# A change to a kernel

A Trainium2 kernel in raw Bass. Each change is traced through the code before it is run; then its result is given, and at the end why.

## The inputs

From the reference program:

~~~python
kernel_name = 'mk_seq_postln_d1_jaxref_r8_66d5f3'
~~~

The reference program's inputs, by name, type and shape:

~~~text
L0_attn_x: float32 [2, 2048, 128]
L0_attn_ln_gamma: float32 [128]
L0_attn_ln_beta: float32 [128]
L0_attn_in_proj_w: float32 [512, 128]
L0_attn_conv_w: float32 [256, 1, 4]
L0_attn_conv_b: float32 [256]
L0_attn_x_proj_w: float32 [96, 256]
L0_attn_dt_proj_w: float32 [256, 64]
L0_attn_dt_proj_b: float32 [256]
L0_attn_A_log: float32 [256, 16]
L0_attn_D: float32 [256]
L0_attn_out_proj_w: float32 [128, 256]
L0_ffn_Wg: float32 [128, 8]
L0_ffn_bg: float32 [8]
L0_ffn_W1: float32 [8, 128, 512]
L0_ffn_b1: float32 [8, 512]
L0_ffn_W2: float32 [8, 512, 128]
L0_ffn_b2: float32 [8, 128]
~~~

## The kernel

This version passes the check below. Parts that the changes do not touch are left out, as marked.

~~~python
from contextlib import ExitStack
import concourse.bass as bass
from concourse import mybir
ALU = mybir.AluOpType
ACT = mybir.ActivationFunctionType
BF16 = mybir.dt.bfloat16
F32 = mybir.dt.float32
U32 = mybir.dt.uint32
AX_X = mybir.AxisListType.X
P = 128
B, L, D = 2, 2048, 128
DI, N, RANK, TAPS = 256, 16, 64, 4
E, H = 8, 512
T = 512
UNITS = B * L // T
TT = T // P
HALVES = DI // P
CH = P // N
ORDER = (0, 2, 1, 3)
QUADS = 8
STEPS = 4 * QUADS
HK = H // P
XP = RANK + 2 * N
NTOK = B * L
MAXT = 2 * NTOK // P + E - 1
ROOM = NTOK // P
REGION = ROOM + 1
ROWS = 2 * NTOK + 2 * E * P
WIDE = 132
K_PARTS = {"base": E, "thresholds": ROOM, "numbers": MAXT, "lane": E, "one8": E, "idc": TT, "spare": 2 * E, "fold": 4 * 32}
K_AT = {}
CONSTS = 0
# ... lines 33 to 35 left out
def fill_order():
    order = [(w, 0) for w in ("T", "u0", "u1", "x", "dt0", "dt1", "c")] + [(w, 1) for w in ("T", "u0", "u1", "z0", "z1")]
    order += [("x", 1), ("dt0", 1), ("dt1", 1), ("T", 2), ("c", 1)] + [(w, 2) for w in ("u0", "u1", "z0", "z1", "x")]
    for j in range(1, UNITS):
        late, early = j + 1 < UNITS, j + 2 < UNITS
        order += [(w, j + 1) for w in ("dt0", "dt1", "c") if late]
        order += [("ranks", j - 2)] if j >= 2 else []
        order += [(w, j + 2) for w in ("T", "u0") if early]
        order += [("out", j - 1)]
        order += [(w, j + 2) for w in ("u1", "z0", "z1") if early]
        order += [("xn", j - 1), ("logits", j - 1)]
        order += [("x", j + 2)] if early else []
    last = UNITS - 1
    return order + [("ranks", last - 1), ("out", last), ("xn", last), ("logits", last), ("ranks", last)]
FILLS = fill_order()
KEPT_BUSY = {3: (4, "dt1", 1), 15: (3, "out", -1), 19: (6, "u1", 2), 23: (3, "z0", 2), 25: (4, "xn", -1), 27: (6, "xn", -1)}
DRAINED_BY_DVE = {(w, u) for w in ("out", "logits", "ranks") for u in range(UNITS)} | {("T", 1), ("u0", 1)}
def fill_of(u, what):
    return FILLS.index((what, u))
def drains_up_to(f):
    by_dve = FILLS[f] in DRAINED_BY_DVE
    return by_dve, sum((w in DRAINED_BY_DVE) == by_dve for w in FILLS[:f + 1])
def mamba_moe(nc, consts, bcsel, du_d, xs, results, x, ln_gamma, ln_beta, in_proj_w, conv_w, conv_b, x_proj_w,
              dt_proj_w, dt_proj_b, A_log, Dskip, out_proj_w, Wg, bg, W1, b1, W2, b2, out):
    with ExitStack() as ctx:
        def sb(name, shape, dt=F32):
            return ctx.enter_context(nc.sbuf_tensor(name, shape, dt))
        def sem(name):
            return ctx.enter_context(nc.semaphore(name))
        def index(entry, engine, most):
            return nc.values_load(entry, engines=(engine,), min_val=0, max_val=most,
                                  skip_runtime_bounds_check_because="the tables are made on the chip within these bounds")
        def after(eng, semaphore, value):
            if value > 0:
                eng.wait_ge(semaphore, value)
        ident = sb("ident", [P, P])
# ... lines 72 to 95 left out
        def const(name):
            return kc[:, K_AT[name][0]:K_AT[name][1]]
# ... lines 98 to 101 left out
        xin = [sb(f"xin{r}", [P, TT, D]) for r in range(4)]
        bst = sb("bst", [P, TT, 6])
        mv = sb("mv", [P, TT, 2])
        minus_half = sb("minus_half", [P, TT])
# ... lines 106 to 130 left out
        wxp_raw = scratch[0:XP, 1536:1792]
        wdt_raw = scratch[:, 1792:1920].rearrange("p (h r) -> p h r", h=HALVES)
        wout_raw = scratch[:, 1920:2176]
        alog_raw = scratch[0:32, 2176:2304]
        alog_nc = scratch[0:32, 2304:2432]
        b1_raw = scratch[0:32, 2432:2560]
        yg = sb("yg", [P, HALVES, T])
        res = sb("res", [P, TT, D])
        cst = sb("cst", [P, TT, 6])
        cmv = sb("cmv", [P, TT, 2])
        cveps = sb("cveps", [P, TT])
        crstd = sb("crstd", [P, TT])
        cnmean = sb("cnmean", [P, TT])
        cnmr = sb("cnmr", [P, TT])
        xn = [sb(f"xn{b}", [P, TT, WIDE]) for b in range(B)]
        xnT = sb("xnT", [P, T])
        lg = sb("lg", [P, TT, E])
        top = sb("top", [P, TT, 8])
        topi = sb("topi", [P, TT, 8], U32)
# ... lines 150 to 200 left out
        bank = [ctx.enter_context(nc.psum_tensor(f"bank{i}", [P, 512], F32)) for i in range(8)]
# ... lines 202 to 227 left out
        s_fd = sem("front_bank_drained_by_act")
# ... lines 229 to 251 left out
        s_bu0 = sem("first_inflow_done_by_tile")
        s_bu = sem("inflow_done")
        s_sc = sem("scan_done")
        s_st = sem("state_kept")
        s_hc = sem("hc_done")
        s_y = sem("y_added")
        s_yd = sem("y_gated")
        s_cst = sem("ln1_stats")
        s_cag = sem("ln1_aggr")
        s_crs = sem("ln1_rstd")
        s_xn = sem("xn_done")
        s_top = sem("top_found")
        s_ti = sem("top_indexed")
        s_exs = sem("ex_shifted")
        s_oh = sem("one_hots")
        s_tk = sem("taken_done")
        s_gex = sem("gate_exp")
        s_es = sem("exp_sum")
        s_er = sem("exp_recip")
# ... lines 271 to 300 left out
        def tile_of(q, j):
            return 16 * (q // 4) + 4 * j + q % 4
        def drained(eng, f):
            by_dve, n = drains_up_to(f)
            eng.wait_ge(s_fv if by_dve else s_fd, n)
        block = ctx.enter_context(nc.Block())
        @block.sync
        def _(sp):
            def load_x(u):
                if u >= 4:
                    drained(sp, fill_of(u - 4, "out"))
                sp.dma_start(xin[u % 4][:], x[u % 2, bass.ds(u // 2 * T, T), :].rearrange("(t p) d -> p t d", p=P))\
                    .then_inc(s_x[u % 4], 16)
# ... lines 314 to 324 left out
            def store_du(u):
                sp.wait_ge(s_du, 2 * u + 2)
                after(sp, s_bu, QUADS * (u - 1) - 1)
                for j in range(4):
                    sp.dma_start(du_d[u % 2].rearrange("h m c (j t) -> j (m c) h t", j=4)[j],
                                 du[32 * j:32 * j + 32, :, :]).then_inc(s_duw[u % 2], 16)
            def store_second_half():
                sp.wait_ge(s_du, 2)
                for j in range(4):
                    sp.dma_start(du_d[0, 1].rearrange("m c (j t) -> j (m c) t", j=4)[j], du[32 * j:32 * j + 32, 1, :])\
                        .then_inc(s_duw[0], 16)
            def store_first_half(j):
                sp.wait_ge(s_du, 1)
                sp.dma_start(du_d[0, 0].rearrange("m c (j t) -> j (m c) t", j=4)[j], du[32 * j:32 * j + 32, 0, :])\
                    .then_inc(s_duw0[j], 16)
            def spread_first_du(j):
                sp.wait_ge(s_duw0[j], 16)
                sp.dma_start(flow[0][:, j, :], du_d[0, 0, 0, :, T * j:T * j + T].unsqueeze(0).broadcast_to([N, CH, T]))\
                    .then_inc(s_dul0[j], 16)
# ... lines 344 to 399 left out
            def load_w1(n):
                e = index(etab[0:1, n:n + 1], mybir.EngineType.SP, E - 1)
                after(sp, e_h, n - 3)
                sp.dma_start(w1r[n % 4], W1.rearrange("e d h -> (e d) h")[bass.ds(e * P, P), :]).then_inc(e_w[n % 4], 16)
            def load_tile(n):
                r = index(rtab[0:1, n:n + 1], mybir.EngineType.SP, E * REGION + E - 1)
                after(sp, e_xT, n - 7)
                after(sp, e_ob, n - 7)
                sp.dma_start(xg[:, n % 8, :], xs[bass.ds(r * P, P), :]).then_inc(e_g[n % 8], 16)
# ... lines 409 to 421 left out
            def load_sum(u):
                for k in range(2):
                    sp.dma_start(ycomb[u][:, k], results[bass.ds(NTOK * k + T * u, T), :]
                                 .rearrange("(p t) d -> p t d", p=P)).then_inc(c_in[u], 16)
            def store(u):
                sp.wait_ge(s_fin, u + 1)
                sp.dma_start(out[u % 2, bass.ds(u // 2 * T, T), :].rearrange("(p t) d -> p t d", p=P),
                             final[u % 4]).then_inc(s_out[u % 4], 16)
# ... lines 430 to 440 left out
        def _(pool):
            chain = [0]
            def link(ins):
                chain[0] += 1
                ins.then_inc(s_k, 1)
                pool.wait_ge(s_k, chain[0])
# ... lines 447 to 449 left out
            link(nc.gpsimd.memset(minus_half[:], -0.5))
            def rsqrt(ve, rs, nm, product, moments, eps, done, u):
                nc.gpsimd.tensor_scalar(ve[:], moments[:, :, 1], eps, None, ALU.add).then_inc(done, 1)
                nc.gpsimd.tensor_scalar(nm[:], moments[:, :, 0], -1.0, None, ALU.mult).then_inc(done, 1)
                pool.wait_ge(done, 4 * u + 2)
                nc.gpsimd.tensor_tensor(rs[:], ve[:], minus_half[:], ALU.pow).then_inc(done, 1)
                pool.wait_ge(done, 4 * u + 3)
                nc.gpsimd.tensor_tensor(product[:], nm[:], rs[:], ALU.mult).then_inc(done, 1)
            def front_rstd(u):
                pool.wait_ge(s_fag, u + 1)
                after(pool, s_xh, u)
                rsqrt(veps, rstd, nmean, nmr, mv, 1e-6, s_frs, u)
            def back_rstd(u):
                pool.wait_ge(s_cag, u + 1)
                after(pool, s_xn, u)
                rsqrt(cveps, crstd, cnmean, cnmr, cmv, 1e-5, s_crs, u)
            def relu_plus_exp(u):
                pool.wait_ge(s_e, u + 2)
                drained(pool, fill_of(u, "dt1"))
                nc.gpsimd.tensor_tensor(relu[:], relu[:], rest[:], ALU.add).then_inc(s_rl, 1)
            def first_relu_plus_exp():
                for h in range(HALVES):
                    pool.wait_ge(s_e, h + 1)
                    drained(pool, fill_of(0, ("dt0", "dt1")[h]))
                    ins = nc.gpsimd.tensor_tensor(relu[:, h, :], relu[:, h, :], rest[:, h, :], ALU.add)
                ins.then_inc(s_rl, 1)
            def times_c(Q, pair):
                u, q = Q // QUADS, Q % QUADS
                pool.wait_ge(s_sc, 4 * Q + 2 * pair + 2)
                after(pool, s_y, Q - 1)
                if q == 0 and pair == 0:
                    drained(pool, fill_of(u, "c"))
                two = slice(pair, 4, 2)
                nc.gpsimd.tensor_tensor(hc[:, Q % 2, two, :], hs[:, Q % 2, two, :],
                                        Crep[u % 3][:].unsqueeze(1).broadcast_to([P, 2, T]), ALU.mult).then_inc(s_hc, 1)
            def less_negative(u):
                pool.wait_ge(s_neg, u)
                nc.gpsimd.tensor_tensor(delta[u % 2][:], relu[:], rest[:], ALU.subtract).then_inc(s_dl, 2)
            def delta_u(u):
                pool.wait_ge(s_dl, 2 * u + 2)
                nc.gpsimd.tensor_tensor(du[:], delta[u % 2][:], uc[u % 3], ALU.mult).then_inc(s_du, 2)
            def shift_ex(u):
                pool.wait_ge(s_top, u + 1)
                nc.gpsimd.tensor_tensor(ex[:], top[:], top[:, :, 0:1].broadcast_to([P, TT, E]), ALU.subtract)\
                    .then_inc(s_exs, 1)
            def mask_ranks(u):
                pool.wait_ge(s_rk, u + 1)
                for k in range(2):
                    ins = nc.gpsimd.tensor_tensor(masked[:, k], oh[:, k], rank[:], ALU.mult)
                ins.then_inc(s_ma, 1)
            def places(u):
                pool.wait_ge(s_pf, u + 1)
                nc.gpsimd.tensor_copy(pos[u % 2][:], posf[:]).then_inc(s_po, 1)
            def tag_rows(u):
                pool.wait_ge(s_xn, u + 1)
                pool.wait_ge(s_er, u + 1)
                pool.wait_ge(s_ti, u + 1)
                row = xn[u % 2]
                nc.gpsimd.tensor_scalar(row[:, :, D], idc, float(T * u), None, ALU.add).then_inc(s_row, 1)
                nc.gpsimd.tensor_copy(row[:, :, D + 1], topi[:, :, 0]).then_inc(s_row, 1)
                nc.gpsimd.tensor_tensor(row[:, :, D + 2], ex[:, :, 0], erec[:], ALU.mult).then_inc(s_row, 1)
                nc.gpsimd.tensor_tensor(second[:], ex[:, :, 1], erec[:], ALU.mult).then_inc(s_row, 1)
                pool.wait_ge(s_row, 5 * u + 4)
                nc.gpsimd.tensor_tensor(row[:, :, D + 3], second[:], row[:, :, D + 2], ALU.subtract).then_inc(s_row, 1)
            def list_rows(u, n):
                if n == 0:
                    pool.wait_ge(s_po, u + 1)
                    pool.wait_ge(s_row, 5 * u + 5)
                    nc.gpsimd.tensor_tensor(carrier[:, u:u + 1], one8[:, 0:1], one8[:, 0:1], ALU.mult)
                nc.gpsimd.indirect_dma_start(
                    out=xs, out_offset=bass.IndirectOffsetOnAxis(ap=pos[u % 2][:, n:n + 1], axis=0),
                    in_=xn[u % 2][:, n % TT, :], in_offset=None).then_inc(s_scat[u % 2], 16)
            def host(j):
                late = j + 1 < UNITS
                for slot in range(2 * QUADS):
# ... lines 525 to 539 left out
                            mask_ranks(j - 2)
                        if slot == 6:
                            places(j - 2)
                            tag_rows(j - 2)
                        if slot in (11, 12, 13, 14):
                            first_row = 2 * (11, 12, 13, 14).index(slot)
                            list_rows(j - 2, first_row)
                            list_rows(j - 2, first_row + 1)
                    if slot == 8 and j >= 1:
                        back_rstd(j - 1)
            front_rstd(0)
            front_rstd(1)
            pool.wait_ge(s_zero, 8)
            for p in range(4):
                rows = sel[32 * p:32 * p + 32, p % 2, :, :].rearrange("r m (n c) -> r m n c", c=CH)
                link(nc.gpsimd.affine_select(out=rows, in_=rows, compare_op=ALU.not_equal, fill=1.0, base=0,
                                             pattern=[[-CH, 4], [0, N], [-1, CH]], channel_multiplier=1))
            link(nc.gpsimd.memset(below[:], 1.0))
            link(nc.gpsimd.affine_select(out=below[:], in_=below[:], compare_op=ALU.is_gt, fill=0.0, base=0,
                                         pattern=[[1, P]], channel_multiplier=-1))
            for b in range(B):
                link(nc.gpsimd.memset(xn[b][:], 0.0))
            link(nc.gpsimd.memset(fills[:], 0.0))
            link(nc.gpsimd.memset(fillb[:], 0.0))
            pool.wait_ge(s_w2, 64)
            nc.gpsimd.tensor_copy(fills[:, :, D], spare[:, 0:E]).then_inc(s_idle, 1)
            nc.gpsimd.tensor_copy(fills[:, :, D + 1], lane).then_inc(s_idle, 1)
            nc.gpsimd.tensor_copy(fillb[:, :, D], spare[:, E:2 * E]).then_inc(s_idle, 1)
            nc.gpsimd.tensor_copy(fillb[:, :, D + 1], lane[:, E - 1:E].broadcast_to([P, E])).then_inc(s_idle, 1)
            first_relu_plus_exp()
            for j in range(UNITS):
                host(j)
            last = UNITS - 1
            shift_ex(last - 1)
# ... lines 574 to 587 left out
            def scatter(n):
                pool.wait_ge(e_id, n + 1)
                pool.wait_ge(e_ob, n + 1)
                nc.gpsimd.tensor_tensor(carrier[:, UNITS + n:UNITS + n + 1], one8[:, 0:1], one8[:, 0:1], ALU.mult)
                nc.gpsimd.indirect_dma_start(
                    out=results, out_offset=bass.IndirectOffsetOnAxis(ap=idn[:, n % 8:n % 8 + 1], axis=0),
                    in_=ybuf[:, n % 8, :], in_offset=None).then_inc(e_sc[n % 8], 16)
            for n in range(MAXT):
                scatter(n)
            for u in range(UNITS):
                pool.wait_ge(s_fe2, 2 * u + 2)
                after(pool, s_fin, u - 3)
                nc.gpsimd.tensor_tensor(frstd[u % 4][:], fveps[u % 4][:], minus_half[:], ALU.pow).then_inc(s_fr2, 1)
                pool.wait_ge(s_fr2, 2 * u + 1)
                nc.gpsimd.tensor_tensor(fnmr[u % 4][:], fnmean[u % 4][:], frstd[u % 4][:], ALU.mult).then_inc(s_fr2, 1)
        @block.tensor
        def _(pe):
            def idle(times):
                for _ in range(times):
                    nc.tensor.matmul(bank[5][:], ones[:], idle_rhs[:])
# ... lines 608 to 628 left out
            def front_bank(u, what):
                f = fill_of(u, what)
                if f >= 2:
                    drained(pe, f - 2)
                return fbank[f % 2]
            def xhat_T(u):
                o = front_bank(u, "T")
                pe.wait_ge(s_xh, u + 1)
                for t in range(TT):
                    ins = nc.tensor.transpose(o[:, P * t:P * t + P], xhat[:, t, :], ident[:])
                ins.then_inc(s_ff, 1)
# ... lines 640 to 650 left out
            def proj_z(u, h):
                o = front_bank(u, ("z0", "z1")[h])
                nc.tensor.matmul(o[:], wzT[:, h, :], hT[u % 2][:, TAPS - 1:]).then_inc(s_ff, 1)
            def late_weights():
                pe.wait_ge(s_w, 64)
                pe.wait_ge(s_al, 1)
                for h in range(HALVES):
                    nc.tensor.transpose(bank[2][:, P * h:P * h + P], wout_raw[:, P * h:P * h + P], ident[:])
                nc.tensor.transpose(bank[3][:, 0:32], alog_nc, ident[0:32, 0:32])
                nc.tensor.transpose(bank[3][:, 32:64], b1_raw, ident[0:32, 0:32]).then_inc(s_pT, 1)
            def first_z(h):
                pe.wait_ge(s_pe, 3)
                nc.tensor.matmul(dbank[h][:], wzT[:, h, :], hT[0][:, TAPS - 1:]).then_inc(s_z0, 1)
            def proj_x(u, hs_):
                o = fbank[fill_of(u, "x") % 2]
                if 0 in hs_:
                    front_bank(u, "x")
                    if u:
                        pe.wait_ge(s_silu, u + 1)
                    else:
                        drained(pe, fill_of(0, "u0"))
                        drained(pe, fill_of(0, "u1"))
                for h in hs_:
                    ins = nc.tensor.matmul(o[0:XP, :], wxpT[:, h, :], uc[u % 3][:, h, :], start=(h == 0), stop=(h == 1))
                if 1 in hs_:
                    ins.then_inc(s_ff, 1)
            def spread_c(u):
                o = front_bank(u, "c")
                drained(pe, fill_of(u, "x"))
                nc.tensor.matmul(o[:], bcs[:, 1, :], xdbl[u % 2][:]).then_inc(s_ff, 1)
            def proj_dt(u, h):
                o = front_bank(u, ("dt0", "dt1")[h])
                drained(pe, fill_of(u, "x"))
                nc.tensor.matmul(o[:], wdtT[:, h, :], xdbl[u % 2][:]).then_inc(s_ff, 1)
            def spread_b(u):
                drained(pe, fill_of(u, "x"))
                after(pe, s_bu, QUADS * u - 1)
                nc.tensor.matmul(Brep[:], bcs[:, 0, :], xdbl[u % 2][:]).then_inc(s_br, 1)
            def spread_pair(R):
                u, r = R // (STEPS // 2), R % (STEPS // 2)
# ... lines 691 to 703 left out
            def add_states(Q):
                u, q = Q // QUADS, Q % QUADS
                pe.wait_ge(s_hc, 2 * Q + 2)
                if q % 4 == 0:
                    after(pe, s_yd, 2 * u + q // 4)
                for j in range(4):
                    ins = nc.tensor.matmul(ybank[32 * j:32 * j + 32, :], fold[:, q % 4, :], hc[:, Q % 2, j, :],
                                           start=(q % 4 == 0), stop=(q % 4 == 3))
                ins.then_inc(s_y, 1)
            def add_skip(u, h):
                nc.tensor.matmul(ybank[:], skip[:, h, :], uc[u % 3][:, h, :], start=False, stop=False)
            def out_proj(u, ts):
                mbank = fbank[fill_of(u, "out") % 2]
                if 0 in ts:
                    front_bank(u, "out")
                    pe.wait_ge(s_yd, 2 * u + 2)
                for t in ts:
                    for h in range(HALVES):
                        ins = nc.tensor.matmul(mbank[:, P * t:P * t + P], yg[:, h, P * t:P * t + P], woutT[:, h, :],
                                               start=(h == 0), stop=(h == 1))
                if TT - 1 in ts:
                    ins.then_inc(s_ff, 1)
            def xn_T(u):
                o = front_bank(u, "xn")
                pe.wait_ge(s_xn, u + 1)
                for t in range(TT):
                    ins = nc.tensor.transpose(o[:, P * t:P * t + P], xn[u % 2][:, t, 0:D], ident[:])
                ins.then_inc(s_ff, 1)
            def logits(u):
                o = front_bank(u, "logits")
                drained(pe, fill_of(u, "xn"))
                for t in range(TT):
                    ins = nc.tensor.matmul(o[:, E * t:E * t + E], xnT[:, P * t:P * t + P], wg_sb[:])
                ins.then_inc(s_ff, 1)
            def keep_busy(newest, times):
                drained(pe, newest - 1)
                for _ in range(times):
                    nc.tensor.matmul(fbank[(newest + 1) % 2][:], ones[:], idle_rhs[:])
            def ranks(u):
                o = front_bank(u, "ranks")
                pe.wait_ge(s_tk, u + 1)
                for t in range(TT + 1):
                    oo = o[:, E * t:E * t + E]
                    for s in range(t):
                        ins = nc.tensor.matmul(oo, ones[:], taken[:, s, :], start=(s == 0), stop=(t == TT and s == TT - 1))
                    if t < TT:
                        nc.tensor.matmul(oo, below[:], taken[:, t, :], start=(t == 0), stop=True)
                ins.then_inc(s_ff, 1)
            def host(j):
                late, early = j + 1 < UNITS, j + 2 < UNITS
                for g in range(STEPS):
# ... lines 755 to 785 left out
                    if g == 16:
                        out_proj(j - 1, (2, 3))
                    if early:
                        if g in (17, 18, 20, 21):
                            conv_u(j + 2, 1, ((17, 18, 20, 21).index(g),))
                        if g == 22:
                            proj_z(j + 2, 0)
                        if g == 24:
                            proj_z(j + 2, 1)
                    if g == 25:
                        xn_T(j - 1)
                    if g == 28:
                        logits(j - 1)
                    if early:
                        if g == 29:
                            proj_x(j + 2, (0,))
                        if g == 30:
                            proj_x(j + 2, (1,))
                    if late and g == 31:
                        spread_b(j + 1)
                    if early and g in KEPT_BUSY:
                        times, what, ahead = KEPT_BUSY[g]
                        keep_busy(fill_of(j + ahead, what), times)
            def first_host(g):
                if g == 2:
                    conv_u(1, 0, (0, 1, 2, 3))
                if g == 3:
                    conv_u(1, 1, (0, 1, 2, 3))
                if g == 4:
                    proj_z(1, 0)
                if g == 5:
                    proj_z(1, 1)
                if g == 8:
                    proj_x(1, (0,))
                if g == 9:
                    proj_x(1, (1,))
                if g == 10:
                    proj_dt(1, 0)
                if g == 12:
                    proj_dt(1, 1)
                if g == 13:
                    xhat_T(2)
                if g == 14:
                    spread_c(1)
                    conv_u(2, 0, (0,))
                if g in (16, 17, 18):
                    conv_u(2, 0, (g - 15,))
                if g in (20, 21, 22, 24):
                    conv_u(2, 1, ((20, 21, 22, 24).index(g),))
                if g == 21:
                    add_skip(0, 0)
                if g == 25:
                    proj_z(2, 0)
                if g == 26:
                    proj_z(2, 1)
                if g == 30:
                    proj_x(2, (0,))
                if g == 31:
                    proj_x(2, (1,))
# ... lines 845 to 870 left out
            def x_T(n):
                pe.wait_ge(e_g[n % 8], 16 * (n // 8 + 1))
                after(pe, e_xe, n - 1)
                nc.tensor.transpose(xT_bank[n % 2][:, 0:P], xg[:, n % 8, 0:D], ident[:]).then_inc(e_xT, 1)
            def hidden(n):
                pe.wait_ge(e_xe, n + 1)
                pe.wait_ge(e_w[n % 4], 16 * (n // 4 + 1))
                after(pe, e_ge, n - 1)
                for k in range(HK):
                    ins = nc.tensor.matmul(h_bank[n % 2][:, P * k:P * k + P], w1r[n % 4][:, P * k:P * k + P],
                                           xTs[:, n % 2, :])
                ins.then_inc(e_h, 1)
            def output(n, e):
                pe.wait_ge(e_ge, n + 1)
                after(pe, e_ob, n - 1)
                for k in range(HK):
                    ins = nc.tensor.matmul(o_bank[n % 2][:, 0:D], hTs[:, n % 2, k, :],
                                           w2_sb[:].rearrange("p e k d -> p (e k d)")[:, bass.ds(e * (HK * D) + k * D, D)],
                                           start=(k == 0), stop=(k == HK - 1))
                ins.then_inc(e_o, 1)
# ... lines 891 to 902 left out
        def _(act):
            def filled(u, what):
                f = fill_of(u, what)
                act.wait_ge(s_ff, f + 1)
                return fbank[f % 2]
            def xhats(u):
                act.wait_ge(s_frs, 4 * u + 4)
                after(act, s_ff, fill_of(u - 1, "T") + 1 if u else 0)
                for t in range(TT):
                    ins = nc.scalar.activation(xhat[:, t, :], xin[u % 4][:, t, :], ACT.Identity, bias=nmr[:, t:t + 1],
                                               scale=rstd[:, t:t + 1])
                ins.then_inc(s_xh, 1)
            def h_evac(u):
                o = filled(u, "T")
                if u >= 2:
                    nc.scalar.copy(hT[u % 2][:, 0:TAPS - 1], hT[u % 2][:, T:]).then_inc(s_carry, 1)
                    act.wait_ge(s_carry, u - 1)
                nc.scalar.activation(hT[u % 2][:, TAPS - 1:], o[:], ACT.Identity, bias=bet[:], scale=gam[:]).then_inc(s_fd, 1)
            def u_evac(u, h):
                o = filled(u, ("u0", "u1")[h])
                if u == 2:
                    drained(act, fill_of(1, "u0"))
                nc.scalar.activation(pre[:, 2 * h, :], o[:], ACT.Identity, bias=cb[:, h:h + 1]).then_inc(s_fd, 1)
            def z_evac(u, h):
                o = filled(u, ("z0", "z1")[h])
                nc.scalar.copy(pre[:, 2 * h + 1, :], o[:]).then_inc(s_fd, 1)
            def first_silus():
                for h in range(HALVES):
                    o = filled(0, ("u0", "u1")[h])
                    nc.scalar.activation(uc[0][:, h, :], o[:], ACT.Silu, bias=cb[:, h:h + 1]).then_inc(s_fd, 1)
                act.wait_ge(s_z0, 1)
                nc.scalar.activation(sz[0][:, 0, :], dbank[0][:], ACT.Silu)
            def last_silu():
                act.wait_ge(s_z0, 2)
                nc.scalar.activation(sz[0][:, 1, :], dbank[1][:], ACT.Silu).then_inc(s_silu, 1)
                act.wait_ge(s_k, 3)
                nc.scalar.activation(scrap[:], minus_half[:], ACT.Exp).then_inc(s_scrap, 1)
            def silus(u):
                drained(act, fill_of(u, "z1"))
                if u == 1:
                    drained(act, fill_of(1, "u0"))
                after(act, s_yd, 2 * (u - 2))
                nc.scalar.activation(gated[u % 3][:], pre[:], ACT.Silu).then_inc(s_silu, 1)
            def xdbl_evac(u):
                o = filled(u, "x")
                after(act, s_br, u - 1)
                nc.scalar.copy(xdbl[u % 2][:], o[0:XP, :]).then_inc(s_fd, 1)
            def c_evac(u):
                o = filled(u, "c")
                after(act, s_hc, 2 * QUADS * (u - 2))
                nc.scalar.copy(Crep[u % 3][:], o[:]).then_inc(s_fd, 1)
            def abs_relu(u, h):
                if h == 0:
                    after(act, s_rl, u)
                    after(act, s_dl, 2 * u)
                o = filled(u, ("dt0", "dt1")[h])
                nc.scalar.activation(rest[:, h, :], o[:], ACT.Abs, bias=dtb[:, h:h + 1]).then_inc(s_abs, 1)
                nc.scalar.activation(relu[:, h, :], o[:], ACT.Relu, bias=dtb[:, h:h + 1]).then_inc(s_fd, 1)
            def exponential(u):
                act.wait_ge(s_abs, 2 * u + 2)
                nc.scalar.activation(rest[:], rest[:], ACT.Exp, scale=-1.0).then_inc(s_e, 1)
            def one_plus(u):
                act.wait_ge(s_e, u + 2)
                if u == 1:
                    for j in range(4):
                        act.wait_ge(s_duw0[j], 16)
                after(act, s_duw[(u - 1) % 2], 64 * ((u - 1) // 2 + 1))
                nc.scalar.activation(minus_w[:], rest[:], ACT.Copy, bias=-1.0, scale=-1.0).then_inc(s_1pe, 1)
            def logarithm(u):
                act.wait_ge(s_1pe, u)
                after(act, s_dr, STEPS // 2 * (u - 1))
                nc.scalar.activation(delta[u % 2][:], minus_w[:], ACT.Ln, scale=-1.0).then_inc(s_ln, 1)
            def negative_part(u):
                act.wait_ge(s_bend, u)
                act.wait_ge(s_rl, u + 1)
                nc.scalar.activation(rest[:], delta[u % 2][:], ACT.Relu, scale=-1.0).then_inc(s_neg, 1)
            def first_softplus():
                for h in range(HALVES):
                    o = filled(0, ("dt0", "dt1")[h])
                    nc.scalar.activation(rest[:, h, :], o[:], ACT.Abs, bias=dtb[:, h:h + 1]).then_inc(s_abs, 1)
                    act.wait_ge(s_abs, h + 1)
                    nc.scalar.activation(rest[:, h, :], rest[:, h, :], ACT.Exp, scale=-1.0).then_inc(s_e, 1)
                    act.wait_ge(s_e, h + 1)
                    nc.scalar.activation(minus_w[:, h, :], rest[:, h, :], ACT.Copy, bias=-1.0, scale=-1.0).then_inc(s_1pe0, 1)
                    nc.scalar.activation(relu[:, h, :], o[:], ACT.Relu, bias=dtb[:, h:h + 1]).then_inc(s_fd, 1)
                xhats(1)
                act.wait_ge(s_pe, 7)
# ... lines 990 to 992 left out
                    nc.scalar.activation(delta[0][:, h, :], minus_w[:, h, :], ACT.Ln, scale=-1.0).then_inc(s_ln0, 1)
            def decay(G):
                u, g = G // STEPS, G % STEPS
                act.wait_ge(s_dr, G // 2 + 1)
                ch = tile_of(g // 4, ORDER[g % 4])
                nc.scalar.activation(dbank[G % 4][:], dbank[G % 4][:], ACT.Exp, scale=negA[:, ch:ch + 1]).then_inc(s_ex, 1)
            def keep(Q):
                act.wait_ge(s_sc, 4 * Q + 4)
                nc.scalar.copy(state[:, Q // QUADS % 2, Q % QUADS, :], hs[:, Q % 2, :, T - 1]).then_inc(s_st, 1)
            def xns(u):
                act.wait_ge(s_crs, 4 * u + 4)
                after(act, s_scat[u % 2], 128 * (u // 2))
                for t in range(TT):
                    ins = nc.scalar.activation(xn[u % 2][:, t, 0:D], res[:, t, :], ACT.Identity, bias=cnmr[:, t:t + 1],
                                               scale=crstd[:, t:t + 1])
                ins.then_inc(s_xn, 1)
            def xnT_evac(u):
                o = filled(u, "xn")
                nc.scalar.copy(xnT[:], o[:]).then_inc(s_fd, 1)
            def gate_exp(u):
                act.wait_ge(s_exs, u + 1)
                nc.scalar.activation(ex[:], ex[:], ACT.Exp).then_inc(s_gex, 1)
            def host(j):
                late, early = j + 1 < UNITS, j + 2 < UNITS
                for g in range(STEPS):
                    decay(STEPS * j + g)
                    if g % 4 == 2 and QUADS * j + g // 4 >= 1:
                        keep(QUADS * j + g // 4 - 1)
                    if g == 10 and j >= 2:
                        gate_exp(j - 2)
                    if g == 22 and j >= 1:
                        xns(j - 1)
                    if g == 25 and j >= 1:
                        xnT_evac(j - 1)
                    if j == 0:
                        first_host(g)
                        continue
                    if late:
                        if g == 2:
                            abs_relu(j + 1, 0)
                        if g == 3:
                            abs_relu(j + 1, 1)
# ... lines 1035 to 1060 left out
            def first_host(g):
                if g == 3:
                    u_evac(1, 1)
                if g == 5:
                    z_evac(1, 0)
                    z_evac(1, 1)
                    silus(1)
                if g == 8:
                    xhats(2)
                if g == 10:
                    xdbl_evac(1)
                if g == 11:
                    abs_relu(1, 0)
                if g == 13:
                    abs_relu(1, 1)
                    exponential(1)
                if g == 14:
                    h_evac(2)
                    one_plus(1)
                if g == 15:
                    c_evac(1)
                if g == 15:
                    logarithm(1)
                if g == 18:
                    negative_part(1)
                if g == 19:
                    u_evac(2, 0)
                if g == 24:
                    u_evac(2, 1)
                if g == 25:
                    z_evac(2, 0)
                if g == 27:
                    z_evac(2, 1)
                    silus(2)
                if g == 31:
                    xdbl_evac(2)
# ... lines 1097 to 1126 left out
            def gelu(n, e):
                act.wait_ge(e_h, n + 1)
                after(act, e_o, n - 1)
                for k in range(HK):
                    ins = nc.scalar.activation(hTs[:, n % 2, k, :], h_bank[n % 2][:, P * k:P * k + P], ACT.Gelu,
                                               bias=b1T[:, bass.ds(e * HK + k, 1)])
                ins.then_inc(e_ge, 1)
# ... lines 1134 to 1144 left out
        def _(dve):
# ... lines 1146 to 1150 left out
            def moments(st, src, mvar, s1, s2, u):
                for t in range(TT):
                    ins = nc.vector.bn_stats(st[:, t, :], src[:, t, :])
                ins.then_inc(s1, 1)
                dve.wait_ge(s1, u + 1)
                for t in range(TT):
                    ins = nc.vector.bn_aggr(mvar[:, t, :], st[:, t, :])
                ins.then_inc(s2, 1)
            def front_stats(u):
                dve.wait_ge(s_x[u % 4], 16 * (u // 4 + 1))
                after(dve, s_frs, 4 * u)
                moments(bst, xin[u % 4], mv, s_fst, s_fag, u)
# ... lines 1163 to 1189 left out
            dve.wait_ge(s_aexp, 1)
            nc.vector.tensor_scalar(negA[:], aexp[:], -1.0, None, ALU.mult).then_inc(s_negA, 1)
            def add_log(u):
                dve.wait_ge(s_ln, u)
                nc.vector.scalar_tensor_tensor(delta[u % 2][:], minus_w[:], 1.0, delta[u % 2][:], ALU.add, ALU.add)\
                    .then_inc(s_bend, 1)
            def first_delta():
                for h in range(HALVES):
                    d = delta[0][:, h, :]
                    dve.wait_ge(s_ln0, h + 1)
                    nc.vector.scalar_tensor_tensor(d, minus_w[:, h, :], 1.0, d, ALU.add, ALU.add).then_inc(s_bend0, 1)
                    dve.wait_ge(s_bend0, h + 1)
                    dve.wait_ge(s_rl, 1)
                    nc.vector.scalar_tensor_tensor(d, d, 0.0, relu[:, h, :], ALU.min, ALU.add).then_inc(s_dl, 1)
                    dve.wait_ge(s_dl, h + 1)
                    nc.vector.tensor_tensor(du[:, h, :], d, uc[0][:, h, :], ALU.mult).then_inc(s_du, 1)
            def second_h():
                f = fill_of(1, "T")
                dve.wait_ge(s_ff, f + 1)
                nc.vector.tensor_scalar(hT[1][:, TAPS - 1:], fbank[f % 2][:], gam[:], bet[:], ALU.mult, ALU.add)\
                    .then_inc(s_fv, 1)
            def second_u():
                f = fill_of(1, "u0")
                dve.wait_ge(s_ff, f + 1)
                nc.vector.tensor_scalar(pre[:, 0, :], fbank[f % 2][:], cb[:, 0:1], None, ALU.add).then_inc(s_fv, 1)
            def inflow(Q):
                u, q = Q // QUADS, Q % QUADS
                if q == 0:
                    dve.wait_ge(s_br, u + 1)
                dve.wait_ge(s_dul[Q % 3], 16 * (Q // 3 + (Q % 3 != 0)))
                nc.vector.tensor_tensor(flow[Q % 3][:], flow[Q % 3][:], Brep[:].unsqueeze(1).broadcast_to([P, 4, T]),
                                        ALU.mult).then_inc(s_bu, 1)
            def first_inflow(j):
                if j == 0:
                    dve.wait_ge(s_br, 1)
                dve.wait_ge(s_dul0[j], 16)
                nc.vector.tensor_tensor(flow[0][:, j, :], flow[0][:, j, :], Brep[:], ALU.mult).then_inc(s_bu0, 1)
                dve.wait_ge(s_bu0, ORDER.index(j) + 1)
            def scan(G):
# ... lines 1229 to 1237 left out
            def post(u, h):
                dve.wait_ge(s_y, QUADS * u + 4 * h + 4)
                if h == 0 and u >= 1:
                    dve.wait_ge(s_ff, fill_of(u - 1, "out") + 1)
                nc.vector.tensor_tensor(yg[:, h, :], ybank[:], sz[u % 3][:, h, :], ALU.mult).then_inc(s_yd, 1)
            def residual(u):
                f = fill_of(u, "out")
                dve.wait_ge(s_ff, f + 1)
                after(dve, s_xn, u)
                nc.vector.scalar_tensor_tensor(res[:].rearrange("p t d -> p (t d)"),
                                               xin[u % 4][:].rearrange("p t d -> p (t d)"), 2.0, fbank[f % 2][:],
                                               ALU.mult, ALU.add).then_inc(s_fv, 1)
            def back_stats(u):
                drained(dve, fill_of(u, "out"))
                after(dve, s_crs, 4 * u)
                moments(cst, res, cmv, s_cst, s_cag, u)
            def best_two(u):
                f = fill_of(u, "logits")
                dve.wait_ge(s_ff, f + 1)
                nc.vector.tensor_tensor(lg[:], fbank[f % 2][:, 0:TT * E].rearrange("p (t e) -> p t e", e=E),
                                        bg_rep[:].unsqueeze(1).broadcast_to([P, TT, E]), ALU.add).then_inc(s_fv, 1)
                drained(dve, f)
                after(dve, s_exs, u)
                for t in range(TT):
                    ins = nc.vector.max(top[:, t, :], lg[:, t, :])
                ins.then_inc(s_top, 1)
                dve.wait_ge(s_top, u + 1)
                after(dve, s_row, 5 * (u - 1) + 2 if u else 0)
                for t in range(TT):
                    ins = nc.vector.max_index(topi[:, t, :], top[:, t, :], lg[:, t, :])
                ins.then_inc(s_ti, 1)
            def one_hots(u):
                dve.wait_ge(s_ti, u + 1)
                after(dve, s_ma, u)
                nc.vector.tensor_tensor(oh[:], lane.unsqueeze(1).unsqueeze(1).broadcast_to([P, 2, TT, E]),
                                        topi[:, :, 0:2].rearrange("p t k -> p k t").unsqueeze(3)
                                        .broadcast_to([P, 2, TT, E]), ALU.is_equal).then_inc(s_oh, 1)
                dve.wait_ge(s_oh, u + 1)
                if u >= 1:
                    dve.wait_ge(s_ff, fill_of(u - 1, "ranks") + 1)
                nc.vector.tensor_tensor(taken[:], oh[:, 0], oh[:, 1], ALU.add).then_inc(s_tk, 1)
            def ranks(u):
                f = fill_of(u, "ranks")
                dve.wait_ge(s_ff, f + 1)
                after(dve, s_ma, u)
                counts = fbank[f % 2][:, 0:(TT + 1) * E].rearrange("p (t e) -> p t e", e=E)
                nc.vector.tensor_tensor(rank[:], counts[:, 0:TT, :], run[:].unsqueeze(1).broadcast_to([P, TT, E]),
                                        ALU.add).then_inc(s_rk, 1)
                dve.wait_ge(s_rk, u + 1)
                nc.vector.tensor_tensor(run[:], run[:], counts[:, TT, :], ALU.add).then_inc(s_fv, 1)
            def place(u):
                dve.wait_ge(s_gex, u + 1)
                nc.vector.reduce_sum(esum[:], ex[:], AX_X).then_inc(s_es, 1)
                dve.wait_ge(s_es, u + 1)
                after(dve, s_row, 5 * u)
                nc.vector.reciprocal(erec[:], esum[:]).then_inc(s_er, 1)
                dve.wait_ge(s_ma, u + 1)
                after(dve, s_po, u)
                nc.vector.reduce_sum(posf[:], masked[:].rearrange("p k t e -> p (k t) e"), AX_X).then_inc(s_pf, 1)
            def host(j):
                late = j + 1 < UNITS
                add_at = 16
                for g in range(STEPS):
# ... lines 1301 to 1309 left out
                        one_hots(j - 2)
                    if g == 6 and j >= 2:
                        ranks(j - 2)
                    if g == 7 and j >= 1:
                        post(j - 1, 1)
                    if g == 11 and j >= 2:
                        place(j - 2)
                    if g == add_at and late:
                        add_log(j + 1)
                    if g == 16 and j >= 1:
                        residual(j - 1)
                    if g == 17 and j >= 1:
                        back_stats(j - 1)
                    if g == 23:
                        post(j, 0)
                    if g == 21 and j + 3 < UNITS:
                        front_stats(j + 3)
                    if g == 29 and j >= 1:
                        best_two(j - 1)
                    if g == 30 and j == UNITS - 1:
                        one_hots(j - 1)
            dve.wait_ge(s_w2, 64)
            nc.vector.tensor_copy(run[:], base).then_inc(s_zero, 1)
            dve.wait_ge(s_zero, 9)
            first_delta()
            second_h()
            for j in range(UNITS):
                host(j)
            last = UNITS - 1
# ... lines 1339 to 1349 left out
            def plan(ins):
                planned[0] += 1
                ins.then_inc(s_plan, 1)
                dve.wait_ge(s_plan, planned[0])
# ... lines 1354 to 1369 left out
            def x_evac(n):
                dve.wait_ge(e_xT, n + 1)
                after(dve, e_h, n - 1)
                nc.vector.tensor_copy(xTs[:, n % 2, :], xT_bank[n % 2][:, 0:P]).then_inc(e_xe, 1)
            def row_facts(n):
# ... lines 1375 to 1382 left out
                nc.vector.scalar_tensor_tensor(prob[:, r], row[:, D + 3:D + 4], is_second[:, r], row[:, D + 2:D + 3],
                                               ALU.mult, ALU.add).then_inc(e_pr, 1)
                after(dve, e_sc[n % 8], 16 * (n // 8))
                nc.vector.scalar_tensor_tensor(idn[:, r], is_second[:, r], float(NTOK), row[:, D:D + 1],
                                               ALU.mult, ALU.add).then_inc(e_id, 1)
            def finish_tile(n, e):
                r = slice(n % 8, n % 8 + 1)
                dve.wait_ge(e_o, n + 1)
                nc.vector.tensor_tensor(ytmp[:, n % 2, :], o_bank[n % 2][:, 0:D], b2_rep[:, bass.ds(e * D, D)],
                                        ALU.add).then_inc(e_ot, 1)
                dve.wait_ge(e_ot, n + 1)
                dve.wait_ge(e_pr, n + 1)
# ... lines 1395 to 1409 left out
            def add_pair(u):
                dve.wait_ge(c_in[u], 32)
                after(dve, s_fin, u - 3)
                nc.vector.tensor_tensor(total[u % 4], ycomb[u][:, 0], ycomb[u][:, 1], ALU.add).then_inc(c_1, 1)
                dve.wait_ge(c_1, u + 1)
                after(dve, s_fa2, u - 1)
                for t in range(TT):
                    ins = nc.vector.bn_stats(fst[u % 2][:, t, :], total[u % 4][:, t, :])
                ins.then_inc(s_fs2, 1)
# ... lines 1419 to 1431 left out
_INS = ["L0_attn_x", "L0_attn_ln_gamma", "L0_attn_ln_beta", "L0_attn_in_proj_w", "L0_attn_conv_w", "L0_attn_conv_b",
        "L0_attn_x_proj_w", "L0_attn_dt_proj_w", "L0_attn_dt_proj_b", "L0_attn_A_log", "L0_attn_D",
        "L0_attn_out_proj_w", "L0_ffn_Wg", "L0_ffn_bg", "L0_ffn_W1", "L0_ffn_b1", "L0_ffn_W2", "L0_ffn_b2"]
def kernel(**inputs):
# ... lines 1436 to 1440 left out
    for name in _INS:
        a = np.ascontiguousarray(inputs[name])
        arrays[name] = a
        args.append(nc.dram_tensor(name, a.shape, mybir.dt.from_np(a.dtype), kind="ExternalInput").ap())
# ... lines 1445 to 1457 left out
    made = [nc.dram_tensor(n, arrays[n].shape, F32, kind="ExternalInput").ap() for n in ("consts", "bcsel")]
    du_d = nc.dram_tensor("du_d", (2, HALVES, 4, CH, 4 * T), F32, kind="Internal").ap()
    xs = nc.dram_tensor("xs", ((E * REGION + E) * P, WIDE), F32, kind="Internal").ap()
    results = nc.dram_tensor("results", (ROWS, D), F32, kind="Internal").ap()
    out = nc.dram_tensor("out", (B, L, D), F32, kind="ExternalOutput").ap()
# ... lines 1463 to 1466 left out
~~~

## The check

Each version is built for the chip and then run in the instruction-level simulator with its race detector on. The run must end, and the outputs must be finite and agree with the reference within bounds. A version can fail by a data race, a semaphore race, a deadlock, NaN or inf, wrong values, a read of memory that it has not written, or a refusal by the build. The simulator fills memory that was never written with NaN and refuses most reads of bytes that still belong to an earlier tile. The race detector takes semaphore waits and drains, with what follows from them, as order. Queue order serves between TensorE's matmuls and transposes, except in the row-tile case below; on another engine it does not order a compute instruction's write after an earlier compute instruction's read, whatever the distance. It also counts as data races, when nothing orders them, two engines on one PSUM bank and 32-partition quadrant, reads included; two matmuls from different row tiles of one tiling mode into one bank and quadrant; and two Pool instructions in which different Q7 cores both read or both write the same 16 partitions, the cores being counted from each operand's start partition. A wait on an engine's compute instruction covers its earlier compute instructions. Most reads of SBUF or PSUM bytes last written under another tensor's name are refused, padding included.

## Change 1, to the kernel above

~~~diff
--- before.py
+++ after.py
@@ -48,8 +48,8 @@
     last = UNITS - 1
     return order + [("ranks", last - 1), ("out", last), ("xn", last), ("logits", last), ("ranks", last)]
 FILLS = fill_order()
-KEPT_BUSY = {3: (4, "dt1", 1), 15: (3, "out", -1), 19: (6, "u1", 2), 23: (3, "z0", 2), 25: (4, "xn", -1), 27: (6, "xn", -1)}
-DRAINED_BY_DVE = {(w, u) for w in ("out", "logits", "ranks") for u in range(UNITS)} | {("T", 1), ("u0", 1)}
+KEPT_BUSY = {3: (4, "dt1", 1), 15: (3, "out", -1), 19: (6, "u1", 2), 23: (3, "z0", 2), 26: (4, "xn", -1), 28: (4, "xn", -1)}
+DRAINED_BY_DVE = {(w, u) for w in ("logits", "ranks") for u in range(UNITS)} | {("out", UNITS - 1)} | {("T", 1), ("u0", 1)}
 def fill_of(u, what):
     return FILLS.index((what, u))
 def drains_up_to(f):
@@ -137,6 +137,10 @@
         yg = sb("yg", [P, HALVES, T])
         res = sb("res", [P, TT, D])
         cst = sb("cst", [P, TT, 6])
+        twice = sb("twice", [P, P])
+        sums = sb("sums", [P, TT])
+        squares = sb("squares", [P, TT])
+        square = sb("square", [P, TT, D])
         cmv = sb("cmv", [P, TT, 2])
         cveps = sb("cveps", [P, TT])
         crstd = sb("crstd", [P, TT])
@@ -258,6 +262,10 @@
         s_yd = sem("y_gated")
         s_cst = sem("ln1_stats")
         s_cag = sem("ln1_aggr")
+        s_tw = sem("two_on_the_diagonal")
+        s_sum = sem("ln1_sums")
+        s_nm = sem("ln1_minus_mean")
+        s_sq = sem("ln1_squares")
         s_crs = sem("ln1_rstd")
         s_xn = sem("xn_done")
         s_top = sem("top_found")
@@ -460,9 +468,21 @@
                 after(pool, s_xh, u)
                 rsqrt(veps, rstd, nmean, nmr, mv, 1e-6, s_frs, u)
             def back_rstd(u):
-                pool.wait_ge(s_cag, u + 1)
+                pool.wait_ge(s_cag, 1)
                 after(pool, s_xn, u)
                 rsqrt(cveps, crstd, cnmean, cnmr, cmv, 1e-5, s_crs, u)
+            def back_mean(u):
+                pool.wait_ge(s_sum, u + 1)
+                after(pool, s_xn, u)
+                nc.gpsimd.tensor_scalar(cnmean[:], sums[:], -1.0 / D, None, ALU.mult).then_inc(s_nm, 1)
+            def back_spread(u):
+                pool.wait_ge(s_sq, u + 1)
+                pool.wait_ge(s_nm, u + 1)
+                nc.gpsimd.tensor_scalar(cveps[:], squares[:], 1.0 / D, 1e-5, ALU.mult, ALU.add).then_inc(s_crs, 2)
+                pool.wait_ge(s_crs, 4 * u + 2)
+                nc.gpsimd.tensor_tensor(crstd[:], cveps[:], minus_half[:], ALU.pow).then_inc(s_crs, 1)
+                pool.wait_ge(s_crs, 4 * u + 3)
+                nc.gpsimd.tensor_tensor(cnmr[:], cnmean[:], crstd[:], ALU.mult).then_inc(s_crs, 1)
             def relu_plus_exp(u):
                 pool.wait_ge(s_e, u + 2)
                 drained(pool, fill_of(u, "dt1"))
@@ -546,7 +566,9 @@
                             list_rows(j - 2, first_row)
                             list_rows(j - 2, first_row + 1)
                     if slot == 8 and j >= 1:
-                        back_rstd(j - 1)
+                        back_mean(j - 1)
+                    if slot == 10 and j >= 1:
+                        back_spread(j - 1)
             front_rstd(0)
             front_rstd(1)
             pool.wait_ge(s_zero, 8)
@@ -561,6 +583,7 @@
                 link(nc.gpsimd.memset(xn[b][:], 0.0))
             link(nc.gpsimd.memset(fills[:], 0.0))
             link(nc.gpsimd.memset(fillb[:], 0.0))
+            nc.gpsimd.tensor_tensor(twice[:], ident[:], ident[:], ALU.add).then_inc(s_tw, 1)
             pool.wait_ge(s_w2, 64)
             nc.gpsimd.tensor_copy(fills[:, :, D], spare[:, 0:E]).then_inc(s_idle, 1)
             nc.gpsimd.tensor_copy(fills[:, :, D + 1], lane).then_inc(s_idle, 1)
@@ -720,7 +743,10 @@
                 for t in ts:
                     for h in range(HALVES):
                         ins = nc.tensor.matmul(mbank[:, P * t:P * t + P], yg[:, h, P * t:P * t + P], woutT[:, h, :],
-                                               start=(h == 0), stop=(h == 1))
+                                               start=(h == 0), stop=(h == 1 and u == UNITS - 1))
+                    if u < UNITS - 1:
+                        pe.wait_ge(s_tw, 1)
+                        ins = nc.tensor.matmul(mbank[:, P * t:P * t + P], twice[:], xin[u % 4][:, t, :], start=False, stop=True)
                 if TT - 1 in ts:
                     ins.then_inc(s_ff, 1)
             def xn_T(u):
@@ -792,14 +818,13 @@
                             proj_z(j + 2, 0)
                         if g == 24:
                             proj_z(j + 2, 1)
-                    if g == 25:
+                    if g == 26:
                         xn_T(j - 1)
-                    if g == 28:
+                    if g == 29:
                         logits(j - 1)
                     if early:
-                        if g == 29:
+                        if g == 30:
                             proj_x(j + 2, (0,))
-                        if g == 30:
                             proj_x(j + 2, (1,))
                     if late and g == 31:
                         spread_b(j + 1)
@@ -999,6 +1024,24 @@
             def keep(Q):
                 act.wait_ge(s_sc, 4 * Q + 4)
                 nc.scalar.copy(state[:, Q // QUADS % 2, Q % QUADS, :], hs[:, Q % 2, :, T - 1]).then_inc(s_st, 1)
+            def residual(u, ts):
+                if ts[0] == 0:
+                    after(act, s_xn, u)
+                    after(act, s_nm, u)
+                o = filled(u, "out")
+                for t in ts:
+                    ins = nc.scalar.activation(res[:, t, :], o[:, P * t:P * t + P], ACT.Identity, accum_out=sums[:, t:t + 1])
+                if TT - 1 in ts:
+                    ins.then_inc(s_fd, 1)
+            def deviations(u, ts):
+                if ts[0] == 0:
+                    act.wait_ge(s_nm, u + 1)
+                    after(act, s_crs, 4 * u)
+                for t in ts:
+                    ins = nc.scalar.activation(square[:, t, :], res[:, t, :], ACT.Square, bias=cnmean[:, t:t + 1],
+                                               accum_out=squares[:, t:t + 1])
+                if TT - 1 in ts:
+                    ins.then_inc(s_sq, 1)
             def xns(u):
                 act.wait_ge(s_crs, 4 * u + 4)
                 after(act, s_scat[u % 2], 128 * (u // 2))
@@ -1020,9 +1063,13 @@
                         keep(QUADS * j + g // 4 - 1)
                     if g == 10 and j >= 2:
                         gate_exp(j - 2)
-                    if g == 22 and j >= 1:
+                    if g in (17, 18) and j >= 1:
+                        residual(j - 1, ((0, 1), (2, 3))[g - 17])
+                    if g in (19, 20) and j >= 1:
+                        deviations(j - 1, ((0, 1), (2, 3))[g - 19])
+                    if g == 24 and j >= 1:
                         xns(j - 1)
-                    if g == 25 and j >= 1:
+                    if g == 27 and j >= 1:
                         xnT_evac(j - 1)
                     if j == 0:
                         first_host(g)
@@ -1250,7 +1297,7 @@
             def back_stats(u):
                 drained(dve, fill_of(u, "out"))
                 after(dve, s_crs, 4 * u)
-                moments(cst, res, cmv, s_cst, s_cag, u)
+                moments(cst, res, cmv, s_cst, s_cag, 0)
             def best_two(u):
                 f = fill_of(u, "logits")
                 dve.wait_ge(s_ff, f + 1)
@@ -1316,17 +1363,13 @@
                         place(j - 2)
                     if g == add_at and late:
                         add_log(j + 1)
-                    if g == 16 and j >= 1:
-                        residual(j - 1)
-                    if g == 17 and j >= 1:
-                        back_stats(j - 1)
                     if g == 23:
                         post(j, 0)
                     if g == 21 and j + 3 < UNITS:
                         front_stats(j + 3)
-                    if g == 29 and j >= 1:
+                    if g == 30 and j >= 1:
                         best_two(j - 1)
-                    if g == 30 and j == UNITS - 1:
+                    if g == 31 and j == UNITS - 1:
                         one_hots(j - 1)
             dve.wait_ge(s_w2, 64)
             nc.vector.tensor_copy(run[:], base).then_inc(s_zero, 1)
~~~

### Trace

**Step 1. The hunks.**
- `KEPT_BUSY`: slots 25/27 become 26/28, with 4 matmuls at 28. `DRAINED_BY_DVE`: `("out", u)` moves to ACT's count `s_fd` for u = 0..6, and `("out", 7)` stays on `s_fv`.
- New SBUF: `twice` [128,128], `sums` and `squares` [128,4], `square` [128,4,128].
- New semaphores: `s_tw`, `s_sum`, `s_nm`, `s_sq`.
- Pool: `back_rstd` waits `s_cag` 1; new `back_mean` (slot 8) and `back_spread` (slot 10); `twice` is made after `fillb`.
- PE: `out_proj` adds a `twice` × `xin` matmul for u < 7; `xn_T`, `logits` and `proj_x` shift to 26, 29 and 30.
- ACT: new `residual` (g 17, 18) and `deviations` (g 19, 20); `xns` moves to 24, `xnT_evac` to 27.
- DVE: `back_stats` passes 0; the in-loop `residual` and `back_stats` calls go; `best_two` moves to 30, `one_hots` to 31.

**Step 2. Counts of the drains.** UNITS = 4096/512 = 8. `drains_up_to` counts fills of one engine in `FILLS` order, so ACT must drain `out` of j-1 after `u0` of j+2 and before `u1` of j+2. ACT's `residual` puts its `s_fd` increment on the t = 3 instruction at g = 18. Where `u_evac` sits for j ≥ 1 is in left-out lines of ACT's `host`, so that place cannot be read here. `load_x(u)` waits `drained(sp, fill_of(u - 4, "out"))`, now on `s_fd`. That ACT instruction ran after `s_ff` of the `out` fill, hence after PE's read of `xin`, so a reload into `xin[u % 4]` is ordered behind the new reader.

**Step 3. `twice`.** The Pool `tensor_tensor` has both inputs `ident` and output `twice`, all SBUF, which Pool may use. Does Pool have `ident` by then? The writer stands in left-out lines. ACT's `act.wait_ge(s_k, 3)` before it reads `minus_half` fits two linked Pool instructions ahead of that memset, which suggests Pool builds `ident`, but this is not printed. The increment `then_inc(s_tw, 1)` meets `pe.wait_ge(s_tw, 1)` once and for good.

**Step 4. The third matmul of `out_proj`.** For each t, h = 0 has `start`, h = 1 accumulates, then `twice` with `start=False`. The Trainium skill's PSUM page says `first_mm` clears the bank's bits over the written quadrants but not its data. Groups t = 0..3 are finished one after another, so the clear at t = 1 harms nothing at t = 0. The product is `twice.T @ xin[:, t, :]`, 2·x for token 128t + p, matching `yg[:, h, P * t:P * t + P]`. For u = 7 the addition is skipped, and DVE's `residual(7)` still multiplies by 2.0. Values agree. `xin` reached PE's view through `s_x`, DVE statistics, Pool `s_frs`, ACT `s_xh` and `xhat_T`.

**Step 5. The last unit's statistics.** With u = 0 passed, `moments` waits `s_cst` ≥ 1 and increments `s_cag` to 1, the only increment now. `back_rstd` waits 1. Its `rsqrt` waits 4·7 + 2 = 30 on `s_crs`, and `back_spread` adds 2 + 1 + 1 = 4 for each of u = 0..6, giving 28 before it. These counts match, provided `back_spread` runs.

**Step 6. The mean chain, first trip, j = 1, u = 0.** ACT at g = 17: `after(act, s_xn, 0)` and `after(act, s_nm, 0)` emit nothing. `filled(0, "out")` waits `s_ff`, and two Identity activations write `res` and `sums[:, 0:1]`, `sums[:, 1:2]`. At g = 18 t = 2 and 3 follow, and the last one does `ins.then_inc(s_fd, 1)`.

Pool at slot 8: `back_mean(0)` begins with `pool.wait_ge(s_sum, u + 1)`, that is `s_sum` ≥ 1.

Who raises `s_sum`? The name is created by this diff as `s_sum = sem("ln1_sums")`. The diff's other line with it is the wait itself. `residual` increments `s_fd` only; `deviations` increments `s_sq`; `back_mean` increments `s_nm`; `back_spread` increments `s_crs`; `out_proj` increments `s_ff`. Could a left-out line do it? Those lines are unchanged by the diff, and the name did not exist before it. So `s_sum` stays 0.

**Step 7. What follows from it.** The Pool queue stops at j = 1, slot 8. The guard is `if slot == 8 and j >= 1`, which is taken at j = 1 whatever the data. `s_nm` therefore stays 0. ACT at g = 19 runs `act.wait_ge(s_nm, u + 1)` = 1 and stops in `deviations(0, (0, 1))`. Decays of later steps sit behind it on ACT, so `s_ex` stops, and the scans behind it starve along with `s_sc`. Pool's own `times_c` for later slots is also behind its wait. PE's `add_states` then lacks `s_hc`. No other engine supplies `s_sum`, so nothing releases the chain.

**Step 8. Could anything fail earlier?** Up to that point the new accesses are `twice`, the extra matmuls and ACT's `residual(0)`.
- `residual(0)` reads the `out` bank after `s_ff`, so no PE write meets it. The next fill of that bank waits `drained(f - 2)`, which is `s_fd`.
- `keep_busy` at g = 15 waits for the fill before `out` and writes `fbank[(newest + 1) % 2]`, the other bank from `out`, so it does not touch the sums being built.
- `res` and `sums` have no earlier reader at u = 0, and `sums` columns are all written before any possible read.
- ACT reading PSUM and writing fp32 SBUF is legal, and the Trainium skill's ScalarE page gives an ACTIVATE an accumulator output. `Square` is among its functions.
- Added SBUF is 512 + 16 + 16 + 2048 = 2592 bytes per partition; the full total cannot be formed from the printed lines.

**Step 9. The other reuses, had the chain run.** `cnmean` is rewritten after `s_xn` reaches u, which covers `deviations(u - 1)` and `xns(u - 1)` on ACT. `sums` is rewritten after `s_nm` reaches u. `squares` and `square` are rewritten after `s_crs` reaches 4u. `res` read by `deviations` follows `s_nm`, meant to follow `s_sum`. The shifted slots are consistent: `logits` at 29 waits `drained(xn)`, supplied at ACT g = 27, and `best_two` at 30 follows. Only the missing increment breaks the chain.

**Step 10. Weighing.** The unraised `s_sum` is met on every schedule in the second unit's host loop. The unseen `u_evac` slots could at most add a doubt about drain order, and the space total is open but growth is small. The forecast is a hang: Pool waits for `s_sum`, ACT waits for `s_nm`, and the run should not end.

Verdict before the run: it deadlocks (chance of passing: 3 in 100).

### Result

The version deadlocked.

~~~text
DeadlockException: Deadlock detected!
simulate(): machine quiescent with 44 timeline(s) still parked — deadlock:
  core 0 I-12039: parked on SemWait { wait: SyncWait { sync_type: semaphore, id: 159, ant_name: Some("decay_done"), wait_mode: sem_ge_imm, wait_value: Some(53), wait_reg: None }, receive_overhead_ns: 11 }
  core 0 I-145: parked on SemWait { wait: SyncWait { sync_type: semaphore, id: 143, ant_name: Some("du_halves_done"), wait_mode: sem_ge_imm, wait_value: Some(6), wait_reg: None }, receive_overhead_ns: 0 }
  core 0 I-2229: parked on SemWait { wait: SyncWait { sync_type: semaphore, id: 170, ant_name: Some("ln1_sums"), wait_mode: sem_ge_imm, wait_value: Some(1), wait_reg: None }, receive_overhead_ns: 35 }
  core 0 I-3882: parked on SemWait { wait: SyncWait { sync_type: semaphore, id: 127, ant_name: Some("front_bank_drained_by_act"), wait_mode: sem_ge_imm, wait_value: Some(27), wait_reg: None }, receive_overhead_ns: 29 }
[cut]
~~~

## Trying a fix

Step 6 found it, and step 7 its spread: I-2229 is parked on `ln1_sums` at 1, and I-12039 on `decay_done` at 53. `back_mean` needs completed sums; ACT's existing `s_fd` increment on t = 3 supplies that, so one awaited count serves both. The message is cut.

~~~diff
--- before.py
+++ after.py
@@ -264,5 +264,4 @@
         s_cag = sem("ln1_aggr")
         s_tw = sem("two_on_the_diagonal")
-        s_sum = sem("ln1_sums")
         s_nm = sem("ln1_minus_mean")
         s_sq = sem("ln1_squares")
@@ -473,5 +472,5 @@
                 rsqrt(cveps, crstd, cnmean, cnmr, cmv, 1e-5, s_crs, u)
             def back_mean(u):
-                pool.wait_ge(s_sum, u + 1)
+                drained(pool, fill_of(u, "out"))
                 after(pool, s_xn, u)
                 nc.gpsimd.tensor_scalar(cnmean[:], sums[:], -1.0 / D, None, ALU.mult).then_inc(s_nm, 1)
~~~

`back_mean` runs only for u = 0..6, whose `out` fills count on `s_fd`; for u = 0 that count is 26, and it covers both halves of `residual`. Pool then raises `s_nm` and releases `deviations`. The risk is a second fault in the later chain, never run before: drain order in ACT's left-out slots, the last unit's tail, or a race. The printed waits seem to cover these, so a pass is likely. Chance of passing: 82 in 100.

The patched version passed the check.

The pass confirms that every `s_fd` wait in `back_mean` is met and that the later chain raises no fault in the simulator; the patched version was not run on a chip. The patch cures the fault. The awaited increment stands on the instruction that writes the last column of `sums`, so no overlap and no part of the change is given up. No other printed place needs mending.

## Why change 1 failed

The deciding rule comes from the code and the message: a wait for at least a count needs instructions that raise the semaphore to that count. Before the change, `back_rstd` waited `s_cag` ≥ u + 1, and DVE's `back_stats` raised `s_cag` once for each unit through `moments`. The change moved the sums of all units but the last to ACT and gave Pool a new semaphore to wait on, which nothing increments. A chip would hang too; the Trainium skill's page on debugging hangs lists unsatisfiable semaphore waits as a cause. Chip: not run.

The trace in hindsight. The trace's forecast was right. Step 6 decided it, by looking for who raises `s_sum`, and step 7 followed the wait to ACT. Both hold. The recounts hold too: 28 before the last unit on `s_crs`, a wait of 30, and 2592 added bytes per partition.

Step 3 rested on left-out lines for the writer of `ident`, and step 2 on unseen `u_evac` slots. Step 7's starved scans lean on the left-out `scan`; the parked wait for `decay_done` 53 fits. The pass of the patched version settles the doubts of steps 2 and 3, and the open space total, for the simulator and the build.

To carry over. When a change adds a semaphore with a wait, find the instruction that increments it; here the producer of the awaited data raised a different, already counted semaphore.
